# A change to a kernel

A Trainium2 kernel in Tile. Each change is traced through the code before it is run; then its result is given, and at the end why.

## The inputs

From the reference program:

~~~python
kernel_name = 'mk_xattn_ffn_d2_seqx_r8_12bbb5'
~~~

The reference program's inputs, by name, type and shape:

~~~text
x: float32 [4, 512, 128]
ctx_1024: float32 [4, 32, 128]
L0_xattn_ln_m_g: float32 [128]
L0_xattn_ln_m_b: float32 [128]
L0_xattn_ln_l_g: float32 [128]
L0_xattn_ln_l_b: float32 [128]
L0_xattn_Wq: float32 [128, 1024]
L0_xattn_Wkv: float32 [128, 2048]
L0_xattn_Wout: float32 [1024, 128]
L0_ffn_router_w: float32 [128, 8]
L0_ffn_router_b: float32 [8]
L0_ffn_w1: float32 [8, 128, 1024]
L0_ffn_w2: float32 [8, 512, 128]
L1_xattn_w_q: float32 [128, 128]
L1_xattn_w_kv: float32 [128, 16]
L1_xattn_w_concat: float32 [128, 128]
L1_ffn_Wr: float32 [128, 8]
L1_ffn_Wg: float32 [8, 128, 256]
L1_ffn_Wu: float32 [8, 128, 256]
L1_ffn_Wd: float32 [8, 256, 128]
~~~

## The kernel

This version passes the check below.

~~~python
from contextlib import ExitStack
import numpy as np
import concourse.bass as bass
import concourse.tile as tile
from concourse import mybir
from concourse._compat import with_exitstack
F32 = mybir.dt.float32
F32R = mybir.dt.float32r
I32 = mybir.dt.int32
AF = mybir.ActivationFunctionType
ALU = mybir.AluOpType
AX = mybir.AxisListType
PSUM = bass.MemoryType.PSUM
DRAM = bass.MemoryType.DRAM
B, S, D = 4, 512, 128
H, DH = 16, 64
CK = 32
NT = S // 128
NE = 8
EPS = 1e-5
GROUPS = ((0, 1), (2, 3))
_C = {}
_n = 0
for _k, _w in (
    ("id", 128), ("one", 128), ("u", 128), ("e0", 1), ("e64", 1), ("nhalf", 4),
    ("m16", 16), ("desc", 8), ("tri", 64), ("s128", 20), ("j", 48), ("sel", 128),
):
    _C[_k] = slice(_n, _n + _w)
    _n += _w
C_N = _n
def const_array():
    c = np.zeros((128, C_N), np.float32)
    p = np.arange(128)
    c[:, _C["id"]] = np.eye(128)
    c[:, _C["one"]] = 1.0
    c[:, _C["u"]] = p[:, None] < p[None, :]
    c[0, _C["e0"]] = 1.0
    c[64, _C["e64"]] = 1.0
    for h in range(4):
        c[64 + h, _C["sel"].start + h * CK : _C["sel"].start + (h + 1) * CK] = 1.0
    c[:, _C["nhalf"]] = -0.5
    c[:, _C["m16"]] = (p[:, None] // 8) == np.arange(16)[None]
    c[:, _C["desc"]] = NE - np.arange(NE)
    c[:, _C["tri"]] = (np.arange(NE)[None, :] <= np.arange(NE)[:, None]).reshape(1, 64)
    c[:, _C["s128"]] = 128 * np.arange(20)
    c[:, _C["j"]] = np.arange(48)
    return c
@with_exitstack
def tile_block(
    ctx, tc, x, ctx_in, lmg, lmb, llg, llb, Wq, Wkv, Wout, rw, rb, w1, w2,
    wq1, wkv1, wcat, Wr, Wg, Wu, Wd, cst_in, out,
):
    nc = tc.nc
    E = ctx.enter_context
    ET = mybir.EngineType
    pass
    one = E(tc.tile_pool(name="one", bufs=1))
    p2 = E(tc.tile_pool(name="p2", bufs=2))
    dr = E(tc.tile_pool(name="dr", bufs=1, space=DRAM))
    psS = E(tc.tile_pool(name="psS", bufs=3, space=PSUM))
    psC = E(tc.tile_pool(name="psC", bufs=2, space=PSUM))
    psV = E(tc.tile_pool(name="psV", bufs=1, space=PSUM))
    psM = E(tc.tile_pool(name="psM", bufs=2, space=PSUM))
    def bank(pool, tag):
        return pool.tile([128, 512], F32, name=f"ps{tag}", tag=tag)
    now = [0]
    todo = {}
    def at(hs, f, *args):
        assert hs >= now[0]
        todo.setdefault(hs, []).append((lambda: f(*args)) if args else f)
    def later(k, f, *args):
        at(now[0] + k, f, *args)
    def tick():
        q = todo.get(now[0], [])
        while q:
            q.pop(0)()
        todo.pop(now[0], None)
        now[0] += 1
    def drain():
        while todo:
            tick()
    def mm(out, lhsT, rhs, start=True, stop=True):
        nc.tensor.matmul(out, lhsT, rhs, start=start, stop=stop)
    def mm3(out, lhs, rhs, start=True, stop=True):
        mm(out, lhs[0], rhs[0], start, False)
        mm(out, lhs[0], rhs[1], False, False)
        mm(out, lhs[1], rhs[0], False, stop)
    def sub_hi(eng, lo, full, hi):
        eng.tensor_tensor(lo, full, hi.bitcast(F32), ALU.subtract)
    def dup(dst, src):
        nc.sync.dma_start(dst.bitcast(F32), src.bitcast(F32))
    def bc(ap, shape):
        return ap.to_broadcast(shape)
    def layer_norm(dst, src, n):
        st = {}
        def stats():
            t = p2.tile([128, NT, 6], F32, name="ln_st", tag="ln_st")
            mv = p2.tile([128, NT, 2], F32, name="ln_mv", tag="ln_mv")
            for i in range(n):
                nc.vector.bn_stats(t[:, i, :], src[:, i, :])
            for i in range(n):
                nc.vector.bn_aggr(mv[:, i, :], t[:, i, :])
            ve = p2.tile([128, NT], F32, name="ln_ve", tag="ln_ve")
            nc.vector.tensor_scalar(ve[:, :n], mv[:, :n, 1], EPS, None, ALU.add)
            rs = p2.tile([128, NT], F32, name="ln_rs", tag="ln_rs")
            nc.gpsimd.tensor_tensor(rs[:, :n], ve[:, :n], nhalf[:, :n], ALU.pow)
            st["mv"], st["rs"] = mv, rs
        def apply():
            mv, rs = st["mv"], st["rs"]
            for i in range(n):
                nc.vector.tensor_scalar(
                    dst[:, i, :], src[:, i, :], mv[:, i, 0:1], rs[:, i : i + 1],
                    ALU.subtract, ALU.mult,
                )
        return stats, apply
    def transposed(z, pool, tag):
        ps = bank(pool, tag)
        for i in range(NT):
            nc.tensor.transpose(ps[:, i * 128 : (i + 1) * 128], z[:, i, :], ident)
        return ps
    xs = one.tile([128, B * NT, 128], F32, name="xs")
    cst = one.tile([128, C_N - 128], F32, name="cst")
    def load_x(b):
        nc.sync.dma_start(xs[:, b * NT : (b + 1) * NT, :], x[b].rearrange("(t p) d -> p t d", p=128))
    load_x(0)
    nc.sync.dma_start(cst, cst_in[:, : C_N - 128])
    ident, ones, nhalf = cst[:, _C["id"]], cst[:, _C["one"]], cst[:, _C["nhalf"]]
    ones32 = ones[:, 0:32]
    gb = one.tile([128, 4], F32, name="gb")
    for i, p in enumerate((llg, llb, lmg, lmb)):
        nc.sync.dma_start(gb[:, i : i + 1], p.rearrange("(p o) -> p o", o=1))
    rws = one.tile([128, NE], F32, name="rws")
    rbs = one.tile([128, NE], F32, name="rbs")
    wrs = one.tile([128, NE], F32, name="wrs")
    wo = one.tile([128, 8, 128], F32, name="wo")
    selm = one.tile([128, 128], F32R, name="selm")
    wp = one.tile([128, 6144], F32R, name="wp", tag="wp")
    whi = wp[:, 0:3072].rearrange("p (i c) -> p i c", i=3)
    wlo = wp[:, 3072:6144].rearrange("p (i c) -> p i c", i=3)
    Wt = [(whi[:, i, :], wlo[:, i, :]) for i in range(3)]
    NS = 4
    big = one.tile([128, NS * 4096], F32R, name="big")
    stk = big.rearrange("p (s k i c) -> p s k i c", s=NS, k=4, i=2)
    RA, RB, LA, LB = ([stk[:, s, k] for s in range(NS)] for k in range(4))
    Ahi = one.tile([128, B, H, CK], F32R, name="Ahi")
    Alo = one.tile([128, B, H, CK], F32R, name="Alo")
    vcz = [one.tile([128, H, DH], F32, name=f"vcz{i}") for i in range(2)]
    vcd = dr.tile([B, CK, H, DH], F32, name="vcd")
    with tc.tile_pool(name="raw", bufs=1) as raw:
        wraw = raw.tile([128, 3, 1024], F32, name="wraw")
        cx = raw.tile([128, 1, 128], F32, name="cx")
        sraw = raw.tile([128, 128], F32, name="sraw")
        nc.sync.dma_start(sraw, cst_in[:, _C["sel"]])
        srcs = (Wq, Wkv[:, 0:1024], Wkv[:, 1024:2048])
        for i in (0, 1):
            nc.scalar.dma_start(wraw[:, i, :], srcs[i])
        nc.scalar.dma_start(cx[:, 0, :], ctx_in.rearrange("b k d -> (b k) d"))
        nc.scalar.dma_start(wraw[:, 2, :], srcs[2])
        nc.scalar.dma_start(wo, Wout.rearrange("(p r) d -> r p d", r=128))
        for b in range(1, B):
            load_x(b)
        nc.sync.dma_start(rws, rw)
        nc.sync.dma_start(rbs, rb.partition_broadcast(128))
        nc.sync.dma_start(wrs, Wr)
        for v in vcz:
            nc.gpsimd.memset(v, 0.0)
        def split_w(i):
            nc.scalar.copy(whi[:, i, :], wraw[:, i, :])
            sub_hi(nc.vector, wlo[:, i, :], wraw[:, i, :], whi[:, i, :])
        lat, V, mcx = {}, {}, {}
        def prep_batch(b):
            z = one.tile([128, NT, 128], F32, name="lnz", tag="lnz")
            n1 = layer_norm(z, xs[:, b * NT : (b + 1) * NT, :], NT)
            n2 = layer_norm(z, z, NT)
            st = {}
            def tr():
                st["ps"] = transposed(z, psM, "m")
            def ev():
                st["lf"] = one.tile([128, 512], F32, name="latf", tag="latf")
                nc.vector.tensor_scalar(st["lf"], st["ps"], gb[:, 0:1], gb[:, 1:2], ALU.mult, ALU.add)
                hi = p2.tile([128, 512], F32R, name="lathi", tag="lathi")
                lo = p2.tile([128, 512], F32R, name="latlo", tag="latlo")
                nc.scalar.copy(hi, st["lf"])
                lat[b] = (hi, lo)
            def lo_():
                hi, lo = lat[b]
                sub_hi(nc.vector, lo, st["lf"], hi)
            return [n1[0], n1[1], n2[0], n2[1], tr, ev, lo_]
        def proj_q(b, pr):
            s = (b * 8 + pr) % NS
            sl = slice(pr * 128, pr * 128 + 128)
            ra, rb_ = RA[s], RB[s]
            ps = bank(psM, "m")
            mm3(ps, (Wt[0][0][:, sl], Wt[0][1][:, sl]), lat[b])
            nc.scalar.copy(ra[0:64, 0, :], ps[0:64, :])
            nc.scalar.copy(ra[64:128, 1, :], ps[64:128, :])
            dup(ra[64:128, 0, :], ra[0:64, 0, :])
            dup(ra[0:64, 1, :], ra[64:128, 1, :])
            def lo():
                sub_hi(nc.vector, rb_[0:64, 0, :], ps[0:64, :], ra[0:64, 0, :])
                sub_hi(nc.vector, rb_[64:128, 1, :], ps[64:128, :], ra[64:128, 1, :])
            later(1, lo)
        def proj_k(b, pr):
            s = (b * 8 + pr) % NS
            sl = slice(pr * 128, pr * 128 + 128)
            la, lb = LA[s], LB[s]
            ps = bank(psM, "m")
            mm3(ps, (Wt[1][0][:, sl], Wt[1][1][:, sl]), lat[b])
            nc.scalar.copy(la[0:64, 0, :], ps[0:64, :])
            nc.scalar.copy(la[64:128, 1, :], ps[64:128, :])
            dup(lb[0:64, 0, :], la[0:64, 0, :])
            dup(lb[64:128, 1, :], la[64:128, 1, :])
            def lo():
                sub_hi(nc.vector, la[64:128, 0, :], ps[0:64, :], la[0:64, 0, :])
                sub_hi(nc.vector, la[0:64, 1, :], ps[64:128, :], la[64:128, 1, :])
            later(1, lo)
        def proj_v(b, g, hh):
            if hh == 0:
                V[(b, g)] = p2.tile([128, NT, 256], F32, name="V", tag="V")
            v = V[(b, g)]
            ps = bank(psM, "m")
            sl = slice(g * 256, g * 256 + 256)
            for i in range(2):
                ts = slice((hh * 2 + i) * 128, (hh * 2 + i) * 128 + 128)
                mm3(
                    ps[:, i * 256 : i * 256 + 256],
                    (lat[b][0][:, ts], lat[b][1][:, ts]),
                    (Wt[2][0][:, sl], Wt[2][1][:, sl]),
                )
            nc.scalar.copy(v[:, hh * 2 : hh * 2 + 2, :].rearrange("p a c -> p (a c)"), ps)
        def prep_ctx():
            cn = raw.tile([128, 1, 128], F32, name="cn")
            for f in layer_norm(cn, cx, 1):
                f()
            ps = bank(psM, "m")
            nc.tensor.transpose(ps[:, 0:128], cn[:, 0, :], ident)
            cT = raw.tile([128, 128], F32, name="cT")
            nc.vector.tensor_scalar(cT, ps[:, 0:128], gb[:, 2:3], gb[:, 3:4], ALU.mult, ALU.add)
            ch = raw.tile([128, 128], F32R, name="ch")
            cl = raw.tile([128, 128], F32R, name="cl")
            nc.scalar.copy(ch, cT)
            sub_hi(nc.vector, cl, cT, ch)
            kT = raw.tile([128, 8, 128], F32, name="kTc")
            qT = raw.tile([128, 8, 128], F32, name="wqT")
            for hh in range(2):
                ps = bank(psM, "m")
                for i in range(4):
                    sl = slice((hh * 4 + i) * 128, (hh * 4 + i) * 128 + 128)
                    mm3(ps[:, i * 128 : i * 128 + 128], (Wt[1][0][:, sl], Wt[1][1][:, sl]), (ch, cl))
                nc.scalar.copy(kT[:, hh * 4 : hh * 4 + 4, :].rearrange("p a c -> p (a c)"), ps)
                ps = bank(psC, "c")
                for i in range(4):
                    sl = slice((hh * 4 + i) * 128, (hh * 4 + i) * 128 + 128)
                    nc.tensor.transpose(ps[:, i * 128 : i * 128 + 128], wraw[:, 0, sl], ident)
                nc.vector.tensor_copy(qT[:, hh * 4 : hh * 4 + 4, :].rearrange("p a c -> p (a c)"), ps)
            for gg in range(2):
                for par in range(2):
                    ps = bank(psS, "s")
                    r = slice(par * 64, par * 64 + 64)
                    for i in range(4):
                        mm(ps[:, i * 128 : i * 128 + 128], qT[r, gg * 4 + i, :], kT[r, gg * 4 + i, :])
                    pv = ps.rearrange("p (h b k) -> p b h k", h=4, b=B)
                    hs = slice(gg * 8 + par, gg * 8 + 8, 2)
                    nc.scalar.copy(Ahi[:, :, hs, :].rearrange("p b h k -> p h b k"), ps.rearrange("p (h b k) -> p h b k", h=4, b=B))
                    for b in range(B):
                        sub_hi(nc.vector, Alo[:, b, hs, :], pv[:, b], Ahi[:, b, hs, :])
            return ch, cl
        def prep_vctx(c):
            vc = raw.tile([128, H * DH], F32, name="vc")
            for hh in range(2):
                ps = bank(psC, "c")
                sl = slice(hh * 512, hh * 512 + 512)
                mm3(ps, c, (Wt[2][0][:, sl], Wt[2][1][:, sl]))
                nc.scalar.copy(vc[:, sl], ps)
            nc.sync.dma_start(vcd.rearrange("b k h d -> (b k) (h d)"), vc)
        def load_vcz(b):
            v = vcz[b % 2]
            for j in range(4):
                nc.sync.dma_start(v[CK * j : CK * j + CK, j::4, :], vcd[b, :, j::4, :])
        def ctx_max(b):
            m = p2.tile([128, H, NT], F32, name="mcx", tag="mcx")
            mcx[b] = m
            def mk(t):
                def f():
                    ps = bank(psC, "c")
                    mm(ps, lat[b][0][:, t * 128 : t * 128 + 128], Ahi[:, b, :, :].rearrange("p h k -> p (h k)"))
                    nc.vector.tensor_reduce(
                        m[:, :, t], ps.rearrange("p (h k) -> p h k", k=CK), AX.X, ALU.max, negate=True
                    )
                return f
            return [mk(t) for t in range(NT)]
        def coarse(b, pr):
            s = (b * 8 + pr) % NS
            s0 = (b * 8 + pr // 2 * 2) % NS
            mc = p2.tile([128, 2, NT], F32, name="mc", tag="mc")
            st = {}
            def mk(i, t):
                def f():
                    ps = bank(psC, "c")
                    mm(ps, RA[s][:, i, t * 128 : t * 128 + 128], LA[s][:, i, :])
                    nc.vector.tensor_reduce(mc[:, i, t : t + 1], ps, AX.X, ALU.max, negate=True)
                return f
            def g0():
                st["m"] = p2.tile([128, 2, NT], F32, name="mm", tag="mm")
                nc.vector.tensor_tensor(st["m"], mc, mcx[b][:, pr * 2 : pr * 2 + 2, :], ALU.min)
            def g1():
                ps = bank(psM, "m")
                nc.tensor.transpose(ps[0:8, 0:128], st["m"].rearrange("p a t -> p (a t)"), ident)
                mT = p2.tile([8, 128], F32R, name="mT", tag="mT")
                nc.scalar.copy(mT, ps[0:8, 0:128])
                if pr % 2 == 0:
                    dup(RB[s][64:66, 0, :], mT)
                else:
                    dup(RB[s][64:65, 0, :], mT[0:4, :])
                    dup(RB[s0][66:68, 0, :], mT)
                dup(RB[s][0:1, 1, :], mT[4:8, :])
            return [mk(i, t) for i in range(2) for t in range(NT)] + [g0, g1]
        acc, osb, P4, half, psvs = {}, {}, {}, {}, {}
        def s_tile(b, pr, i, kt):
            s = (b * 8 + pr) % NS
            ps = bank(psS, "s")
            ks = slice(kt * 128, kt * 128 + 128)
            mm(ps, LA[s][:, i, ks], RA[s][:, i, :], True, False)
            r = slice(0, 65) if i == 0 else slice(0, 128)
            mm(ps, LB[s][r, i, ks], RB[s][r, i, :], False, True)
            P = pP.tile([128, 512], F32, name="P", tag="P")
            nc.scalar.activation(P, ps, AF.Exp, scale=DH ** -0.5)
            return P
        def ctx_tile(b, g):
            s0 = (b * 8 + g * 2) % NS
            ps = bank(psS, "s")
            ah = Ahi[:, b, g * 4 : g * 4 + 4, :].rearrange("p h k -> p (h k)")
            al = Alo[:, b, g * 4 : g * 4 + 4, :].rearrange("p h k -> p (h k)")
            mm3(ps, (ah, al), lat[b], True, False)
            mm(ps, selm[64:68, :], RB[s0][64:68, 0, :], False, True)
            P = p2.tile([128, 512], F32, name="P4", tag="P4")
            nc.scalar.activation(P, ps, AF.Exp, scale=DH ** -0.5)
            P4[(b, g)] = P
        def accum(b, h, kt, P):
            k = (b, h)
            if kt % 2 == 0:
                half[k] = P
            elif kt == 1:
                a = pA.tile([128, 512], F32, name="acc", tag="acc")
                nc.vector.tensor_tensor(a, half[k], P, ALU.add)
                acc[k] = a
            else:
                a = acc[k]
                nc.gpsimd.tensor_tensor(half[k], half[k], P, ALU.add)
                nc.gpsimd.tensor_tensor(a, a, half[k], ALU.add)
        def av(b, pr, kt, Ps):
            v = V[(b, pr // 2)]
            if kt == 0:
                psvs[(b, pr)] = bank(psV, "v")
            psv = psvs[(b, pr)]
            for i in range(2):
                hh = (pr % 2) * 2 + i
                mm(psv[i * 64 : i * 64 + 64, :], v[:, kt, hh * 64 : hh * 64 + 64], Ps[i], kt == 0, False)
            for i in range(2):
                accum(b, pr * 2 + i, kt, Ps[i])
            if kt == 3:
                p4 = P4[(b, pr // 2)]
                mm(psv, vcz[b % 2][:, pr * 2 : pr * 2 + 2, :].rearrange("p h d -> p (h d)"), p4, False, True)
                o = pO.tile([128, 512], F32, name="osb", tag="osb")
                nc.scalar.copy(o, psv)
                osb[(b, pr)] = o
                for i in range(2):
                    h = pr * 2 + i
                    j = slice(CK * (h % 4), CK * (h % 4) + CK)
                    a = acc[(b, h)]
                    nc.gpsimd.tensor_tensor(a[j, :], a[j, :], p4[j, :], ALU.add)
        def den(b, g):
            ps = bank(psM, "m")
            for j in range(4):
                mm(ps[32 * j : 32 * j + 32, :], ones32, acc.pop((b, g * 4 + j)))
            r = one.tile([128, 512], F32, name="rec", tag="rec")
            nc.scalar.copy(r, ps)
            def rc(c):
                sl = slice(c * 128, c * 128 + 128)
                nc.vector.reciprocal(r[:, sl], r[:, sl])
            for c in range(4):
                later(1 + c, rc, c)
            R = [p2.tile([128, 512], F32, name="R", tag="R") for _ in range(2)]
            def spread():
                for pp in range(2):
                    for i in range(2):
                        for d in range(2):
                            o = i * 64 + d * 32
                            q0 = (pp * 2 + i) * 32
                            nc.sync.dma_start(R[pp][o : o + 32, :], r[q0 : q0 + 32, :])
            later(4, spread)
            def mul(pp):
                o = osb[(b, g * 2 + pp)]
                nc.vector.tensor_tensor(o, o, R[pp], ALU.mult)
            later(8, mul, 0)
            later(9, mul, 1)
        def outproj(b, g):
            ps = bank(psM, "m")
            for t in range(NT):
                for pp in range(2):
                    o = osb[(b, g * 2 + pp)]
                    mm(ps[:, t * 128 : t * 128 + 128], o[:, t * 128 : t * 128 + 128], wo[:, g * 2 + pp, :],
                       pp == 0, pp == 1)
            xt = xs[:, b * NT : (b + 1) * NT, :].rearrange("p t d -> p (t d)")
            later(1, lambda: nc.vector.tensor_tensor(xt, ps, xt, ALU.add))
        st0 = prep_batch(0)
        st0[0]()
        st0[1]()
        st0[2]()
        split_w(0)
        for f in st0[3:]:
            f()
        proj_q(0, 0)
        drain()
        split_w(1)
        proj_k(0, 0)
        nc.vector.tensor_copy(selm, sraw)
        e64, e0, zc = cst[:, _C["e64"]], cst[:, _C["e0"]], cst[:, 1:2]
        for s in range(NS):
            nc.gpsimd.tensor_copy(LB[s][64:128, 0, :], bc(e64[64:128], [64, 512]))
            nc.gpsimd.tensor_copy(LB[s][0:64, 1, :], bc(e0[0:64], [64, 512]))
            nc.gpsimd.tensor_copy(RB[s][64:128, 0, :], bc(zc[64:128], [64, 512]))
            nc.gpsimd.tensor_copy(RB[s][0:64, 1, :], bc(e64[0:64], [64, 512]))
        drain()
        cpar = prep_ctx()
        split_w(2)
        prep_vctx(cpar)
    pO = E(tc.tile_pool(name="pO", bufs=4))
    pP = E(tc.tile_pool(name="pP", bufs=10))
    pA = E(tc.tile_pool(name="pA", bufs=6))
    sm = E(tc.tile_pool(name="sm", bufs=1))
    bufs, scat = {}, {}
    zero = pP.tile([128, 512], F32, name="zero", tag="P")[:, 0:128]
    nc.vector.memset(zero, 0.0)
    def mkbuf(key, ntl):
        xd = dr.tile([ntl * 128, 128], F32, name=f"xd{key}")
        yd = dr.tile([ntl * 128, 128], F32, name=f"yd{key}")
        nc.sync.dma_start(xd.rearrange("(j p) d -> p j d", p=128), bc(zero[:, None, :], [128, ntl, 128]))
        bufs[key], scat[key] = (xd, yd), []
    class Route:
        def __init__(self, key, bs, w, bias, topk):
            self.key, self.bs, self.w, self.bias, self.topk = key, bs, w, bias, topk
            self.n = len(bs) * NT
            self.ntl = self.n * topk + NE - 1
            self.z = {}
            self.ready = False
            self.lg = sm.tile([128, self.n, NE], F32, name=f"lg{key}", tag="lg", bufs=2)
        def logits(self, b):
            z = sm.tile([128, NT, 128], F32, name="zr", tag="zr", bufs=2)
            self.z[b] = z
            s, a = layer_norm(z, xs[:, b * NT : (b + 1) * NT, :], NT)
            st = {}
            def tr():
                ps = transposed(z, psM, "m")
                st["zT"] = pP.tile([128, 512], F32, name="zT", tag="P")
                nc.scalar.copy(st["zT"], ps)
            def lg():
                ps = bank(psM, "m")
                for t in range(NT):
                    mm(ps[:, t * NE : t * NE + NE], st["zT"][:, t * 128 : t * 128 + 128], self.w)
                i = self.bs.index(b) * NT
                dst = self.lg[:, i : i + NT, :]
                pl = ps[:, 0 : NT * NE].rearrange("p (t e) -> p t e", e=NE)
                if self.bias is None:
                    nc.vector.tensor_copy(dst, pl)
                else:
                    nc.vector.tensor_tensor(dst, pl, bc(self.bias[:, None, :], [128, NT, NE]), ALU.add)
            return [s, a, tr, lg]
        def top(self, src):
            n = self.n
            desc = bc(cst[:, None, _C["desc"]], [128, n, NE])
            m = sm.tile([128, n, 1], F32, name="mx", tag="mx", bufs=2)
            nc.vector.tensor_reduce(m[:, :, 0], src, AX.X, ALU.max)
            q = sm.tile([128, n, NE], F32, name="q", tag="q", bufs=2)
            nc.vector.tensor_tensor(q, src, bc(m, [128, n, NE]), ALU.is_equal)
            nc.vector.tensor_tensor(q, q, desc, ALU.mult)
            k = sm.tile([128, n, 1], F32, name="k", tag="k", bufs=2)
            nc.vector.tensor_reduce(k[:, :, 0], q, AX.X, ALU.max)
            O = sm.tile([128, n, NE], F32, name="O", tag="O", bufs=2)
            nc.vector.tensor_tensor(O, q, bc(k, [128, n, NE]), ALU.is_equal)
            return m, O
        def choose(self):
            n, lg = self.n, self.lg
            m1, O1 = self.top(lg)
            self.Os = [O1]
            if self.topk == 1:
                ex = sm.tile([128, n, NE], F32, name="ex", tag="q", bufs=2)
                nc.vector.tensor_tensor(ex, lg, bc(m1, [128, n, NE]), ALU.subtract)
                nc.scalar.activation(ex, ex, AF.Exp)
                self.ex = ex
                self.Ot = O1
            else:
                l2 = sm.tile([128, n, NE], F32, name="l2", tag="l2")
                nc.vector.scalar_tensor_tensor(l2, O1, -3.0e38, lg, ALU.mult, ALU.add)
                m2, O2 = self.top(l2)
                self.Os.append(O2)
                d = sm.tile([128, n], F32, name="dl", tag="dl")
                nc.vector.tensor_tensor(d, m2[:, :, 0], m1[:, :, 0], ALU.subtract)
                nc.scalar.activation(d, d, AF.Exp)
                self.ex = d
                self.Ot = sm.tile([128, n, NE], F32, name="Ot", tag="Ot")
                nc.vector.tensor_tensor(self.Ot, O1, O2, ALU.add)
        def counts(self):
            n, cur, k = self.n, self.Ot, 1
            while k < n:
                nxt = sm.tile([128, n, NE], F32, name="C", tag="C", bufs=2)
                nc.vector.tensor_copy(nxt[:, 0:k, :], cur[:, 0:k, :])
                nc.vector.tensor_tensor(nxt[:, k:n, :], cur[:, k:n, :], cur[:, 0 : n - k, :], ALU.add)
                cur, k = nxt, k * 2
            ex = sm.tile([128, n, NE], F32, name="Cx", tag="Cx")
            nc.vector.tensor_tensor(ex, cur, self.Ot, ALU.subtract)
            ps = bank(psM, "m")
            fl = lambda a: a.rearrange("p t e -> p (t e)")
            mm(ps[:, 0 : n * NE], cst[:, _C["u"]], fl(self.Ot), True, False)
            mm(ps[:, 0 : n * NE], ones, fl(ex), False, True)
            mm(ps[:, n * NE : n * NE + NE], ones, cur[:, n - 1, :])
            self.ps = sm.tile([128, (n + 1) * NE], F32, name="cn", tag="cn")
            nc.scalar.copy(self.ps, ps[:, 0 : (n + 1) * NE])
        def weights(self):
            n = self.n
            if self.topk == 1:
                s = sm.tile([128, n], F32, name="ws", tag="ws")
                nc.vector.tensor_reduce(s, self.ex, AX.X, ALU.add)
                w = one.tile([128, n], F32, name=f"w{self.key}")
                nc.vector.reciprocal(w, s)
                self.wts = [w]
            else:
                s = sm.tile([128, n], F32, name="ws", tag="ws")
                nc.vector.tensor_scalar(s, self.ex, 1.0, None, ALU.add)
                wa = one.tile([128, n], F32, name=f"wa{self.key}")
                wb = one.tile([128, n], F32, name=f"wb{self.key}")
                nc.vector.reciprocal(wa, s)
                nc.vector.tensor_tensor(wb, wa, self.ex, ALU.mult)
                self.wts = [wa, wb]
        def places(self):
            n, ntl, ps = self.n, self.ntl, self.ps
            cnt = sm.tile([128, NE, 1], F32, name="cnt", tag="cnt")
            nc.vector.tensor_copy(cnt[:, :, 0], ps[:, n * NE : n * NE + NE])
            g = sm.tile([128, NE, n], F32, name="g", tag="l2")
            s128 = cst[:, None, _C["s128"]][:, :, 0:n]
            nc.vector.tensor_tensor(g, bc(cnt, [128, NE, n]), bc(s128, [128, NE, n]), ALU.is_gt)
            nt = sm.tile([128, 1, NE], F32, name="nt", tag="nt")
            nc.vector.tensor_reduce(nt[:, 0, :], g, AX.X, ALU.add)
            g2 = sm.tile([128, NE, NE], F32, name="g2", tag="g2")
            tri = cst[:, _C["tri"]].rearrange("p (a b) -> p a b", b=NE)
            nc.vector.tensor_tensor(g2, bc(nt, [128, NE, NE]), tri, ALU.mult)
            end = sm.tile([128, 1, NE], F32, name="end", tag="end")
            nc.vector.tensor_reduce(end[:, 0, :], g2, AX.X, ALU.add)
            base = sm.tile([128, 1, NE], F32, name="base", tag="base")
            nc.vector.tensor_tensor(base, end, nt, ALU.subtract)
            nc.vector.tensor_scalar(base, base, 128.0, None, ALU.mult)
            rk = sm.tile([128, n, NE], F32, name="rk", tag="Cx")
            pr = ps[:, 0 : n * NE].rearrange("p (t e) -> p t e", e=NE)
            nc.vector.tensor_tensor(rk, pr, bc(base, [128, n, NE]), ALU.add)
            self.pos = []
            for i, O in enumerate(self.Os):
                w = sm.tile([128, n, NE], F32, name="pw", tag="q", bufs=2)
                nc.vector.tensor_tensor(w, rk, O, ALU.mult)
                pf = sm.tile([128, n], F32, name="pf", tag="pf")
                nc.vector.tensor_reduce(pf, w, AX.X, ALU.add)
                pi = one.tile([128, n], I32, name=f"pos{self.key}{i}")
                nc.vector.tensor_copy(pi, pf)
                self.pos.append(pi)
            te = pP.tile([128, 512], F32, name="te", tag="P")[0:1, 0 : ntl * NE].rearrange("p (j e) -> p j e", e=NE)
            jj = cst[0:1, _C["j"]][:, 0:ntl, None]
            nc.vector.tensor_tensor(te, bc(end[0:1], [1, ntl, NE]), bc(jj, [1, ntl, NE]), ALU.is_le)
            tf = sm.tile([1, ntl], F32, name="tf", tag="tf")
            nc.vector.tensor_reduce(tf, te, AX.X, ALU.add)
            self.ti = one.tile([1, ntl], I32, name=f"ti{self.key}")
            nc.vector.tensor_scalar(self.ti, tf, float(NE - 1), None, ALU.min)
        def scatter(self, t):
            key = self.key
            for pi in self.pos:
                ins = nc.gpsimd.indirect_dma_start(
                    out=bufs[key][0], out_offset=bass.IndirectOffsetOnAxis(ap=pi[:, t : t + 1], axis=0),
                    in_=self.z[self.bs[t // NT]][:, t % NT, :], in_offset=None,
                ).ins
                tc.declare_no_dep(ins, group=key, reason="no two scatters of a group write the same row")
                tc.add_to_no_dep_group(key, ins)
                scat[key].append(ins)
            if t == self.n - 1:
                self.ready = True
    def ffn(r, wh, wl, wd, F, ticks):
        _, es = nc.values_load_multi_w_load_instructions(
            r.ti[0:1, :], engines=[mybir.EngineType.PE], min_val=0, max_val=NE - 1,
            skip_runtime_bounds_check_because="the expert number is clamped to 0..7 where it is computed",
        )
        xd, yd = bufs[r.key]
        nch = F // 128
        LD = 4
        xt, xT, act, aTs = {}, {}, {}, {}
        ring = p2.tile([128, 4, 2, 128], F32R, name="ring", tag="V")
        def load(j):
            if j < r.ntl and j % LD == 0:
                m = min(LD, r.ntl - j)
                xt[j // LD] = t = pP.tile([128, LD, 128], F32, name="xt", tag="P")
                ld = nc.sync.dma_start(
                    t[:, 0:m, :], xd[j * 128 : (j + m) * 128, :].rearrange("(j p) d -> p j d", p=128)
                ).ins
                for ins in scat[r.key]:
                    tc.add_manual_dep(
                        ld, ins.name,
                        mybir.DependencyInfo(mybir.DependencyClass.Sync, mybir.DependencyReason.DATA),
                        reason="a tile's rows may come from any of the scatters",
                    )
        def X(j):
            if j >= r.ntl:
                return
            ps = bank(psM, "m")
            nc.tensor.transpose(ps[:, 0:128], xt[j // LD][:, j % LD, :], ident)
            xh, xl = ring[:, j % 4, 0, :], ring[:, j % 4, 1, :]
            nc.scalar.copy(xh, ps[:, 0:128])
            sub_hi(nc.vector, xl, ps[:, 0:128], xh)
            xT[j] = (xh, xl)
        def Hs(j):
            e, xx = es[j], xT.pop(j)
            if 2 * F > 512:
                h = [bank(psS, "s"), bank(psC, "c")]
            else:
                h = [bank(psS, "s")]
            for c, ps in enumerate(h):
                mm3(ps, xx, (wh(e, c), wl(e, c)))
            a = h[0][:, 0:F]
            g = h[1] if len(h) == 2 else h[0][:, F : 2 * F]
            th = pP.tile([128, 512], F32, name="th", tag="P")[:, 0:F]
            nc.scalar.activation(th, a, AF.Tanh, scale=0.5)
            nc.vector.scalar_tensor_tensor(th, th, 1.0, a, ALU.add, ALU.mult)
            nc.vector.scalar_tensor_tensor(th, th, 0.5, g, ALU.mult, ALU.mult)
            act[j] = th
        def T(j):
            if not 0 <= j < r.ntl:
                return
            th = act.pop(j)
            ps = bank(psM, "m")
            for c in range(nch):
                nc.tensor.transpose(ps[:, c * 128 : c * 128 + 128], th[:, c * 128 : c * 128 + 128], ident)
            aT = pP.tile([128, 512], F32, name="aT", tag="P")[:, 0:F]
            nc.scalar.copy(aT, ps[:, 0:F])
            aTs[j] = aT
        def Y(j):
            if not 0 <= j < r.ntl:
                return
            aT = aTs.pop(j)
            py = bank(psV, "v")
            for c in range(nch):
                mm(py[:, 0:128], aT[:, c * 128 : c * 128 + 128], wd(es[j], c), c == 0, c == nch - 1)
            y = pO.tile([128, 512], F32, name="y", tag="osb")[:, 0:128]
            nc.scalar.copy(y, py[:, 0:128])
            nc.sync.dma_start(yd[j * 128 : j * 128 + 128, :], y)
        load(0)
        load(4)
        X(0)
        X(1)
        for j in range(r.ntl + 2):
            load(j + 8)
            if j < r.ntl:
                Hs(j)
            if ticks == 2:
                tick()
            T(j - 1)
            X(j + 2)
            Y(j - 2)
            tick()
    def combine(r, b, t):
        i = r.bs.index(b) * NT + t
        xt = xs[:, b * NT + t, :]
        for pi, w in zip(r.pos, r.wts):
            yg = pA.tile([128, 512], F32, name="yg", tag="acc")[:, 0:128]
            nc.gpsimd.indirect_dma_start(
                out=yg, out_offset=None, in_=bufs[r.key][1],
                in_offset=bass.IndirectOffsetOnAxis(ap=pi[:, i : i + 1], axis=0),
            )
            later(3, lambda yg=yg, w=w: nc.vector.scalar_tensor_tensor(
                xt, yg, w[:, i : i + 1], xt, ALU.mult, ALU.add))
    Mh = Ahi.rearrange("p b h k -> p b (h k)")
    Ml = Alo.rearrange("p b h k -> p b (h k)")
    VW = [vcz[b // 2][:, (b % 2) * 8 : (b % 2) * 8 + 8, :].rearrange("p a c -> p (a c)") for b in range(B)]
    m16 = bc(cst[:, _C["m16"]][:, :, None], [128, H, CK])
    def prep_l1():
        st = {}
        fs = []
        def a():
            t = one.tile([128, NT, 128], F32, name="l1in", tag="lnz")
            st["cx"], st["wq"], st["wc"], st["wk"] = t[:, 0], t[:, 1], t[:, 2], t[:, 3, 0:16]
            nc.sync.dma_start(st["cx"], ctx_in.rearrange("b k d -> (b k) d"))
            nc.sync.dma_start(st["wq"], wq1)
            nc.sync.dma_start(st["wk"], wkv1)
            nc.sync.dma_start(st["wc"], wcat)
        def b_():
            ps = bank(psM, "m")
            nc.tensor.transpose(ps[:, 0:128], st["cx"], ident)
            nc.tensor.transpose(ps[:, 128:256], st["wq"], ident)
            st["cT"] = pA.tile([128, 512], F32, name="cT1", tag="acc")
            nc.scalar.copy(st["cT"][:, 0:256], ps[:, 0:256])
            wt = st["cT"][:, 256:512].rearrange("p (i h c) -> p i h c", i=2, c=8)
            for i in range(2):
                nc.vector.tensor_copy(wt[:, i], bc(st["wk"][:, None, i * 8 : i * 8 + 8], [128, 16, 8]))
        def c():
            ps = bank(psM, "m")
            for i in range(2):
                mm(ps[:, i * 128 : i * 128 + 128], st["cT"][:, 256 + i * 128 : 384 + i * 128], st["cT"][:, 0:128])
            kv = one.tile([128, 512], F32, name="kv1", tag="latf")[:, 0:256]
            nc.scalar.copy(kv, ps[:, 0:256])
            st["kv"] = kv.rearrange("p (a b k) -> p a b k", a=2, b=B)
        fs += [a, None, b_, None, c, None]
        def d(b, i):
            bd = pA.tile([128, H, CK], F32, name="bd", tag="acc")
            nc.vector.tensor_tensor(bd, bc(st["kv"][:, i, b, None, :], [128, H, CK]), m16, ALU.mult)
            st[("bd", i, b)] = bd
        def e(b):
            ps = bank(psM, "m")
            mm(ps, st["cT"][:, 128:256], st[("bd", 0, b)].rearrange("p h k -> p (h k)"))
            nc.scalar.copy(Mh[:, b], ps)
            sub_hi(nc.vector, Ml[:, b], ps, Mh[:, b])
        def f(b):
            ps = bank(psM, "m")
            bd = st[("bd", 1, b)]
            for j in range(4):
                mm(ps[:, j * 128 : j * 128 + 128], bd[:, j * 4 : j * 4 + 4, :].rearrange("p h k -> p (h k)"), st["wc"])
            nc.scalar.copy(VW[b], ps)
        for b in range(B):
            fs += [lambda b=b: d(b, 0), lambda b=b: d(b, 1), lambda b=b: e(b), lambda b=b: f(b)]
        return fs
    def attn1_prep(b):
        st = {}
        z = pA.tile([128, NT, 128], F32, name="z1", tag="acc")
        s, a = layer_norm(z, xs[:, b * NT : (b + 1) * NT, :], NT)
        def tr():
            st["ps"] = transposed(z, psM, "m")
            zh = p2.tile([128, 512], F32R, name="zh", tag="lathi")
            nc.scalar.copy(zh, st["ps"])
            zl = p2.tile([128, 512], F32R, name="zl", tag="latlo")
            sub_hi(nc.vector, zl, st["ps"], zh)
            st["z"] = (zh, zl)
        return st, [s, a, tr, None]
    def attn1_tile(st, b, t):
        ts = slice(t * 128, t * 128 + 128)
        q = {}
        def s():
            q["s"] = bank(psS, "s")
            mm3(q["s"], (st["z"][0][:, ts], st["z"][1][:, ts]), (Mh[:, b], Ml[:, b]))
        def mx():
            s3 = q["s"].rearrange("p (h k) -> p h k", k=CK)
            q["m"] = sm.tile([128, H, 1], F32, name="mx1", tag="mx1", bufs=2)
            nc.vector.tensor_reduce(q["m"][:, :, 0], s3, AX.X, ALU.max)
            q["P"] = pP.tile([128, H, CK], F32, name="P1", tag="P")
            nc.vector.tensor_tensor(q["P"], s3, bc(q["m"], [128, H, CK]), ALU.subtract)
            nc.scalar.activation(q["P"], q["P"], AF.Exp, scale=8.0 ** -0.5)
        def su():
            d = sm.tile([128, H, 1], F32, name="sm1", tag="sm1", bufs=2)
            nc.vector.tensor_reduce(d[:, :, 0], q["P"], AX.X, ALU.add)
            rc = sm.tile([128, H, 1], F32, name="rc1", tag="rc1", bufs=2)
            nc.vector.reciprocal(rc, d)
            nc.gpsimd.tensor_tensor(q["P"], q["P"], bc(rc, [128, H, CK]), ALU.mult)
        def tr():
            ps = bank(psM, "m")
            Pf = q["P"].rearrange("p h k -> p (h k)")
            for j in range(4):
                nc.tensor.transpose(ps[:, j * 128 : j * 128 + 128], Pf[:, j * 128 : j * 128 + 128], ident)
            q["T"] = pP.tile([128, 512], F32, name="PT", tag="P")
            nc.scalar.copy(q["T"], ps)
        def o():
            q["o"] = bank(psV, "v")
            for j in range(4):
                mm(q["o"][:, 0:128], q["T"][:, j * 128 : j * 128 + 128], VW[b][:, j * 128 : j * 128 + 128], j == 0, j == 3)
            xt = xs[:, b * NT + t, :]
            nc.vector.tensor_tensor(xt, q["o"][:, 0:128], xt, ALU.add)
        return [(0, s), (1, mx), (3, su), (5, tr), (6, o)]
    we = {}
    def experts_space():
        we["t"] = t = one.tile([128, 6144], F32, name="we", tag="wp")
        we["stg"] = [t[:, 4096 + i * 1024 : 5120 + i * 1024] for i in range(2)]
    def split_to(hi, lo, raw_):
        nc.scalar.copy(hi, raw_)
        sub_hi(nc.gpsimd, lo, raw_, hi)
    def w1_load(e):
        nc.sync.dma_start(we["stg"][e % 2], w1[e])
    def w1_split(e):
        o = e * 2048
        split_to(big[:, o : o + 1024], big[:, o + 1024 : o + 2048], we["stg"][e % 2])
    def w2_load():
        for e in range(0, NE, 4):
            nc.sync.dma_start(
                we["t"][:, e * 512 : e * 512 + 2048].rearrange("p (e c d) -> p e c d", e=4, c=4),
                w2[e : e + 4].rearrange("e (c p) d -> p e c d", p=128),
            )
    def wgu_load(e):
        nc.sync.dma_start(we["stg"][e % 2][:, 0:256], Wg[e])
        nc.sync.dma_start(we["stg"][e % 2][:, 256:512], Wu[e])
    def wgu_split(e):
        o = e * 1024
        split_to(big[:, o : o + 512], big[:, o + 512 : o + 1024], we["stg"][e % 2][:, 0:512])
    def wd_load():
        nc.sync.dma_start(we["t"][:, 0:2048].rearrange("p (e c d) -> p e c d", e=NE, c=2), Wd.rearrange("e (c p) d -> p e c d", p=128))
    units = [(b, g) for b in range(B) for g in range(4)]
    def U(u):
        return units[u] if 0 <= u < len(units) else None
    for i, bs in enumerate(GROUPS):
        mkbuf(f"0{i}", len(bs) * NT + NE - 1)
        mkbuf(f"1{i}", 2 * len(bs) * NT + NE - 1)
    load_vcz(0)
    proj_q(0, 1)
    proj_k(0, 1)
    drain()
    proj_v(0, 0, 0)
    proj_v(0, 0, 1)
    for f in ctx_max(0) + coarse(0, 0) + coarse(0, 1):
        f()
    proj_q(0, 2)
    proj_k(0, 2)
    drain()
    r0 = [Route(f"0{i}", bs, rws, rbs, 1) for i, bs in enumerate(GROUPS)]
    def run_at(h, fs, step=1):
        for i, f in enumerate(fs):
            if f is not None:
                at(h + i * step, f)
        return h + len(fs) * step
    pend = []
    base = now[0]
    def slot(u):
        cur, nx, nx2, pv, pv2 = U(u), U(u + 1), U(u + 2), U(u - 1), U(u - 2)
        h0 = base + u * 16
        if pv2:
            at(h0 + 4, outproj, *pv2)
        if pv:
            at(h0 + 8, den, *pv)
        if nx:
            b, g = nx
            at(h0 + 0, proj_q, b, g * 2 + 1)
            at(h0 + 1, proj_k, b, g * 2 + 1)
            for h, f in zip((0, 1, 2, 2, 3, 3, 4, 5, 5, 6), coarse(b, g * 2)):
                at(h0 + h, f)
            for h, f in zip((6, 7, 8, 9, 9, 10, 11, 12, 12, 13), coarse(b, g * 2 + 1)):
                at(h0 + h, f)
            at(h0 + 3, proj_v, b, g, 0)
            at(h0 + 14, proj_v, b, g, 1)
            if g == 0:
                at(h0 + 6, load_vcz, b)
        if nx2:
            b, g = nx2
            if g == 0:
                for h, f in zip((0, 1, 2, 3, 5, 6, 7), prep_batch(b)):
                    at(h0 + h, f)
                for h, f in zip((11, 13, 14, 15), ctx_max(b)):
                    at(h0 + h, f)
            at(h0 + 10, proj_q, b, g * 2)
            at(h0 + 12, proj_k, b, g * 2)
    def route_tail(r, h, gap):
        h = run_at(h, [r.choose, r.counts, r.weights, None, r.places, None], 1)
        for t in range(r.n):
            at(h + t * gap, r.scatter, t)
        return h + r.n * gap
    for u in range(len(units)):
        slot(u)
        h0 = base + u * 16
        if u == 8:
            run_at(h0, r0[0].logits(0), 2)
        if u == 11:
            run_at(h0, r0[0].logits(1), 2)
        if u == 12:
            route_tail(r0[0], h0 + 2, 4)
        if u == 15:
            at(h0, experts_space)
            at(h0, w2_load)
            for e in range(4):
                at(h0 + e * 4, w1_load, e)
                at(h0 + e * 4 + 3, w1_split, e)
        b, g = units[u]
        for n in range(8):
            pp, kt = divmod(n, 4)
            pr = g * 2 + pp
            if n == 3:
                ctx_tile(b, g)
            Ps = [s_tile(b, pr, i, kt) for i in range(2)]
            pend.append((b, pr, kt, Ps))
            tick()
            if len(pend) > 1:
                av(*pend.pop(0))
            tick()
    slot(16)
    slot(17)
    while pend:
        av(*pend.pop(0))
    for e in range(4, 8):
        w1_load(e)
        w1_split(e)
    def wh0(e, c):
        return big[:, bass.ds(e * 2048 + c * 512, 512)]
    def wl0(e, c):
        return big[:, bass.ds(e * 2048 + 1024 + c * 512, 512)]
    def wd0(e, c):
        return we["t"][:, bass.ds(e * 512 + c * 128, 128)]
    def wh1(e, c):
        return big[:, bass.ds(e * 1024, 512)]
    def wl1(e, c):
        return big[:, bass.ds(e * 1024 + 512, 512)]
    def wd1(e, c):
        return we["t"][:, bass.ds(e * 256 + c * 128, 128)]
    h = now[0]
    run_at(h, prep_l1(), 1)
    hb = base + 17 * 16 + 8
    run_at(max(hb - 8, h), r0[1].logits(2), 2)
    e_ = run_at(hb, r0[1].logits(3), 1)
    route_tail(r0[1], e_, 1)
    ffn(r0[0], wh0, wl0, wd0, 512, 2)
    while not r0[1].ready:
        tick()
    def second(i):
        bs = GROUPS[i]
        r1.append(Route(f"1{i}", bs, wrs, None, 2))
        r = r1[i]
        h = now[0] + 2
        for b in bs:
            for t in range(NT):
                at(h + t, combine, r0[i], b, t)
            hp = h + 8
            def go(b=b):
                st, fs = attn1_prep(b)
                h1 = run_at(now[0], fs, 1)
                for t in range(NT):
                    for k, f in attn1_tile(st, b, t):
                        at(h1 + t * 2 + k, f)
                at(h1 + 8 + 6, lambda: run_at(now[0], r.logits(b), 1))
                done[b] = h1 + 8 + 6 + 6
                if b == bs[-1]:
                    at(done[b], lambda: route_tail(r, now[0], 1))
            at(hp, go)
            h = hp + 4
    done = {}
    r1 = []
    second(0)
    ffn(r0[1], wh0, wl0, wd0, 512, 2)
    second(1)
    wd_load()
    for e in range(NE):
        wgu_load(e)
        wgu_split(e)
    while not r1[0].ready:
        tick()
    ffn(r1[0], wh1, wl1, wd1, 256, 1)
    while not r1[1].ready:
        tick()
    def finish(i):
        h = now[0]
        for b in GROUPS[i]:
            for t in range(NT):
                at(h, combine, r1[i], b, t)
                h += 1
            at(h + 4, lambda b=b: nc.sync.dma_start(
                out[b].rearrange("(t p) d -> p t d", p=128), xs[:, b * NT : (b + 1) * NT, :]))
    finish(0)
    ffn(r1[1], wh1, wl1, wd1, 256, 1)
    finish(1)
    drain()
_INS = [
    "x", "ctx_1024", "L0_xattn_ln_m_g", "L0_xattn_ln_m_b", "L0_xattn_ln_l_g", "L0_xattn_ln_l_b",
    "L0_xattn_Wq", "L0_xattn_Wkv", "L0_xattn_Wout", "L0_ffn_router_w", "L0_ffn_router_b", "L0_ffn_w1",
    "L0_ffn_w2", "L1_xattn_w_q", "L1_xattn_w_kv", "L1_xattn_w_concat", "L1_ffn_Wr", "L1_ffn_Wg",
    "L1_ffn_Wu", "L1_ffn_Wd",
]
def kernel(**inputs):
    import concourse.bacc as _bacc
    from concourse.bass_utils import run_bass_kernel_spmd as _run
    nc = _bacc.Bacc("TRN2", target_bir_lowering=False, num_devices=1)
    arrays, args = {}, []
    for name in _INS:
        a = np.ascontiguousarray(inputs[name])
        arrays[f"in_{name}_dram"] = a
        args.append(nc.dram_tensor(f"in_{name}_dram", a.shape, mybir.dt.from_np(a.dtype), kind="ExternalInput").ap())
    c = const_array()
    arrays["in_const_dram"] = c
    args.append(nc.dram_tensor("in_const_dram", c.shape, F32, kind="ExternalInput").ap())
    args.append(nc.dram_tensor("out_0_dram", (B, S, D), F32, kind="ExternalOutput").ap())
    with tile.TileContext(nc) as tc:
        tile_block(tc, *args)
    r = _run(nc, [arrays], core_ids=[0])
    return r.results[0]["out_0_dram"]
~~~

## The check

Each version is built for the chip and then run in the instruction-level simulator with its race detector on. The run must end, and the outputs must be finite and agree with the reference within bounds. A version can fail by a data race, a semaphore race, a deadlock, NaN or inf, wrong values, a read of memory that it has not written, or a refusal by the build. The simulator fills memory that was never written with NaN and refuses most reads of bytes that still belong to an earlier tile. Tile gives a tile its slot at its first write; tiles of one tag take their slots in the order in which the code first writes them, while other ready work may be reordered; a deadlock over slots is found when the kernel is built.

## Change 1, to the kernel above

~~~diff
--- before.py
+++ after.py
@@ -415,12 +415,11 @@
         split_w(1)
         proj_k(0, 0)
         nc.vector.tensor_copy(selm, sraw)
-        e64, e0, zc = cst[:, _C["e64"]], cst[:, _C["e0"]], cst[:, 1:2]
         for s in range(NS):
-            nc.gpsimd.tensor_copy(LB[s][64:128, 0, :], bc(e64[64:128], [64, 512]))
-            nc.gpsimd.tensor_copy(LB[s][0:64, 1, :], bc(e0[0:64], [64, 512]))
-            nc.gpsimd.tensor_copy(RB[s][64:128, 0, :], bc(zc[64:128], [64, 512]))
-            nc.gpsimd.tensor_copy(RB[s][0:64, 1, :], bc(e64[0:64], [64, 512]))
+            nc.vector.memset(LB[s][64:65, 0, :], 1.0)
+            nc.vector.memset(LB[s][0:64, 1, :], 0.0)
+            nc.vector.memset(LB[s][0:1, 1, :], 1.0)
+            nc.vector.memset(RB[s][0:64, 1, :], 0.0)
         drain()
         cpar = prep_ctx()
         split_w(2)
~~~

### Trace

1. The diff has one hunk, in the setup before `drain()` and `prep_ctx()`.
 - It drops the names `e64`, `e0` and `zc`.
 - It drops four GpSimd copies per stack slot `s` (0..3): LB plane 0 rows 64:128, LB plane 1 rows 0:64, RB plane 0 rows 64:128, RB plane 1 rows 0:64.
 - It adds four Vector memsets per slot: LB plane 0 row 64 = 1.0, LB plane 1 rows 0:64 = 0.0, LB plane 1 row 0 = 1.0, RB plane 1 rows 0:64 = 0.0.
 - All are views of `big`, dtype F32R. No pool tag, PSUM bank or size changes.

2. Are the removed names read later? `e64`, `e0` and `zc` appear only in the removed lines. The columns in `_C` stay, so `C_N` and every other constant slice keep their offsets. No name is left dangling.

3. What values did the old code give? `cst[64, e64]` = 1 and the rest 0, so LB plane 0 had row 64 = 1 and rows 65..127 = 0. `e0` gave LB plane 1 row 0 = 1 and rows 1..63 = 0. `zc` is column 1 of the identity; on rows 64..127 it is 0. `e64[0:64]` is 0. The new values agree wherever both versions write. The new code leaves LB plane 0 rows 65:128 and RB plane 0 rows 64:128 unwritten.

4. Does `s_tile` read the unwritten rows? For i = 0, `r = slice(0, 65)`, so it takes rows 0..64 of LB and RB. LB rows 0..63 come from `dup(lb[0:64, 0, :], la[0:64, 0, :])`, and row 64 from the memset. RB rows 0..63 come from `lo()` in `proj_q`. RB row 64 comes from `g1`: `dup(RB[s][64:66, 0, :], mT)` for even pr (8×128 = 2×512 elements), or `dup(RB[s][64:65, 0, :], mT[0:4, :])` for odd pr. For slots 0 and 1, `coarse(0, 0) + coarse(0, 1)` run before the first `s_tile`. Slots 2 and 3 get theirs in the slot of u = 0, ahead of unit 1. Rows 65..127 of plane 0 are never in this read.

5. For i = 1 the read is rows 0..127 of plane 1. LB: row 0 = 1, rows 1..63 = 0, rows 64..127 from `dup(lb[64:128, 1, :], ...)`. RB: row 0 from `dup(RB[s][0:1, 1, :], mT[4:8, :])`, rows 1..63 zero by memset, rows 64..127 from `lo()`. Every byte has a writer, and the product matches the old one.

6. `ctx_tile` reads `RB[s0][64:68, 0, :]`. For (0,0), s0 = 0: rows 64:66 from pr 0, and rows 66:68 from pr 1 through `dup(RB[s0][66:68, 0, :], mT)`. For (0,1), s0 = 2, with pr 2 and 3. For the last unit, (3,3), s0 = (24+6)%4 = 2, again filled by pr 6 and 7. Four rows are read and four are written, so losing the zero fill exposes no NaN here.

7. Ordering: LB plane 1 row 0 is written twice on Vector, zero then one; Tile tracks that overlap as a write after write. The later DMA onto RB row 0 of plane 1 is likewise tracked against the memset. `proj_q(0, 0)` and `proj_k(0, 0)` write the other halves (rows 0:64 of plane 0, rows 64:128 of plane 1), which are disjoint. No race appears. After attention, `big` is rewritten by `split_to` over 8×2048 = 16384 columns, so the gaps are not read as weights either.

8. Are the operands legal? Start partitions are 64 and 0, both quadrant starts, and one-row spans are ordinary. The output is SBUF. The dtype is the open point: `big` is F32R and the memsets take it without `.bitcast(F32)`. Every other memset in the kernel, on `vcz` and `zero`, targets F32. F32R data elsewhere comes from a converting copy or subtract, or from a DMA with both sides bitcast. Even zeros were made by copying the identity column `zc`, and `selm` is loaded as F32 then copied. The Trainium skill does not say whether a memset may have a float32r output. That roundabout construction is evidence for a dtype restriction, not proof of one.

9. Weighing: data coverage, values and ordering all close, the riskiest dropped fill by `r = slice(0, 65)` and `RB[s0][64:68, 0, :]`. What remains is `nc.vector.memset` with an F32R destination, a new kind of operand in this kernel. If it is not accepted, the build refuses it before anything runs. The forecast leans to a refusal by the build, with a pass as the only serious alternative.

Verdict before the run: the build refuses it (chance of passing: 36 in 100).

### Result

The version was refused by the build.

~~~text
AssertionError: memset: ap has dtype dt.float32r, which MEMSET cannot write (the compiler back end fails NEFF generation with NCC_IXCG864, an ISA check); memset a float32 bitcast of the access pattern instead, ap.bitcast(dt.float32), which fills it with the constant's float32 bits (a float32r matmul truncates the low 12 mantissa bits of whatever the tile holds)
  line 974, in kernel: tile_block(tc, *args)
  line 419, in tile_block: nc.vector.memset(LB[s][64:65, 0, :], 1.0)
~~~

## Trying a fix

Step 8 found the fault, and step 9 forecast the refusal. The message's `dt.float32r` is the dtype of `big`, and line 419 is the first of the four added memsets. All four need the float32 view that it asks for; 0.0 and 1.0 lose nothing to truncation.

~~~diff
--- before.py
+++ after.py
@@ -417,8 +417,8 @@
         nc.vector.tensor_copy(selm, sraw)
         for s in range(NS):
-            nc.vector.memset(LB[s][64:65, 0, :], 1.0)
-            nc.vector.memset(LB[s][0:64, 1, :], 0.0)
-            nc.vector.memset(LB[s][0:1, 1, :], 1.0)
-            nc.vector.memset(RB[s][0:64, 1, :], 0.0)
+            nc.vector.memset(LB[s][64:65, 0, :].bitcast(F32), 1.0)
+            nc.vector.memset(LB[s][0:64, 1, :].bitcast(F32), 0.0)
+            nc.vector.memset(LB[s][0:1, 1, :].bitcast(F32), 1.0)
+            nc.vector.memset(RB[s][0:64, 1, :].bitcast(F32), 0.0)
         drain()
         cpar = prep_ctx()
~~~

Each memset now writes float32 through a view of the same bytes, as `dup` already does with its destinations, so the dtype refusal should go. The rows and values stay those of steps 3 to 6, which cover every row that `s_tile` and `ctx_tile` read. The remaining risk is a fault hidden behind the refusal: a check on float32r matmul operands written as float32, or a changed order of work. A pass is much more likely. Chance of passing: 88 in 100.

The patched version passed the check.

The run confirms that MEMSET takes the float32 views and that the narrower fill gives right outputs without a race; the patched version was not run on a chip. The patch cures the fault: the instruction itself now writes float32 bytes. It adds no order and gives up no part of the change. All four memsets were patched together, and the code shows no other memset to mend.

## Why change 1 failed

MEMSET cannot write a float32r access pattern; the rule comes from the message, which names an ISA check behind it. A slice or `rearrange` of `big` keeps its dtype. Before the change these rows were filled by `nc.gpsimd.tensor_copy` from F32 columns of `cst`, and a copy may write float32r.

On a chip. The build refuses this version, so no program exists and nothing reaches a chip.

The trace in hindsight. The forecast was right, and step 8 decided it: from how the kernel builds its zeros it inferred a dtype restriction, which the message confirms. One detail of step 7 is false: `big` is not rewritten only after attention. At `u == 15` the code schedules `w1_split` for experts 0 to 3, over columns 0 to 8191 (stack slots 0 and 1), while the last unit still uses slots 2 and 3. The step's conclusion that the gaps are not read as weights still holds, because the splits write all 16384 columns. The patched version leaves the same rows without a fill and passes, which bears out steps 4 to 6 on coverage. It also keeps the four memsets in their order, zero then one on LB plane 1 row 0, so step 7's ordering was run with the race detector on.

To carry over. When a constant fill changes from a copy to a memset, check the dtype of the access pattern that the memset writes, which a slice takes from its tile and a bitcast replaces: a float32r access pattern is refused by MEMSET, while a memset of its float32 bitcast, or a copy from F32 constants into the same rows, builds.
